# A tenth expert-weight slot laid over half of the h2 rows, which are parked in DRAM and reloaded for the final sum

A Trainium2 kernel in raw Bass, reviewed for correctness before it was run.

## The reference

~~~python
import numpy as np
import jax
import jax.numpy as jnp
def _softmax(x, axis=-1):
    return jax.nn.softmax(x, axis=axis)
def _gelu(x):
    return jax.nn.gelu(x, approximate=True)
def _silu(x):
    return jax.nn.silu(x)
def _sigmoid(x):
    return jax.nn.sigmoid(x)
def _layernorm(x, axis=-1, eps=1e-05):
    m = jnp.mean(x, axis=axis, keepdims=True)
    v = jnp.var(x, axis=axis, keepdims=True)
    return (x - m) / jnp.sqrt(v + eps)
def _scatter_add(tgt, idx, src, axis=0):
    return tgt.at[idx].add(src)
def _segment_sum(src, seg, n):
    return jax.ops.segment_sum(src, seg, n)
kernel_name = 'mk_lm_tower_d1_tok_ids1024_r4_8096b7'
def setup_inputs(seed: int=0):
    np.random.seed(seed)
    _w = jnp.asarray
    def _rec_inputs():
        import jax
        import jax.numpy as jnp
        _rk = jax.random.key(seed)
        x = jax.random.randint(jax.random.fold_in(_rk, 1), (32, 128), 0, 64, jnp.int32)
        return x
    x = _rec_inputs()
    def _L0_tok_setup():
        import jax, jax.numpy as jnp
        import numpy as np
        B, S, E, C, H = (8, 256, 256, 64, 16)
        LN_EPS = 1e-05
        key = jax.random.key(seed)
        ks = jax.random.split(key, 12)
        sc = 0.02
        return {'input_seq': jax.random.randint(ks[0], (B, S), 0, C, dtype=jnp.int64), 'emb_W': jax.random.normal(ks[1], (E, C), jnp.float32) * sc, 'emb_b': jax.random.normal(ks[2], (E,), jnp.float32) * sc, 'Wq': jax.random.normal(ks[3], (E, E), jnp.float32) * sc, 'bq': jax.random.normal(ks[4], (E,), jnp.float32) * sc, 'Wk': jax.random.normal(ks[5], (E, E), jnp.float32) * sc, 'bk': jax.random.normal(ks[6], (E,), jnp.float32) * sc, 'Wv': jax.random.normal(ks[7], (E, E), jnp.float32) * sc, 'bv': jax.random.normal(ks[8], (E,), jnp.float32) * sc, 'Wo': jax.random.normal(ks[9], (E, E), jnp.float32) * sc, 'bo': jax.random.normal(ks[10], (E,), jnp.float32) * sc}
    _L0_tok_all = _L0_tok_setup()
    _L0_tok_in = {k: v for k, v in _L0_tok_all.items() if k in ('emb_W', 'emb_b', 'Wq', 'bq', 'Wk', 'bk', 'Wv', 'bv', 'Wo', 'bo')}
    del _L0_tok_all
    def _L0_attn_setup():
        import jax, jax.numpy as jnp
        import numpy as np
        B, S, HID, NH = (8, 1024, 256, 16)
        D = HID // NH
        LN_EPS = 1e-05
        def _l2norm(a):
            n = jnp.sqrt(jnp.sum(a * a, axis=-1, keepdims=True))
            return a / jnp.maximum(n, 1e-12)
        key = jax.random.key(seed)
        ks = jax.random.split(key, 8)
        s = 0.02
        x = jax.random.normal(ks[0], (B, S, HID), jnp.float32)
        Wq = jax.random.normal(ks[1], (HID, NH * D), jnp.float32) * s
        Wk = jax.random.normal(ks[2], (HID, NH * D), jnp.float32) * s
        Wv = jax.random.normal(ks[3], (HID, NH * D), jnp.float32) * s
        Wbeta = jax.random.normal(ks[4], (HID, NH), jnp.float32) * s
        Wg = jax.random.normal(ks[5], (HID, NH * D), jnp.float32) * s
        Wout = jax.random.normal(ks[6], (NH * D, HID), jnp.float32) * s
        ln_g = jnp.ones((NH * D,), jnp.float32)
        ln_b = jnp.zeros((NH * D,), jnp.float32)
        return {'x': x, 'Wq': Wq, 'Wk': Wk, 'Wv': Wv, 'Wbeta': Wbeta, 'Wg': Wg, 'Wout': Wout, 'ln_g': ln_g, 'ln_b': ln_b}
    _L0_attn_all = _L0_attn_setup()
    _L0_attn_in = {k: v for k, v in _L0_attn_all.items() if k in ('Wq', 'Wk', 'Wv', 'Wbeta', 'Wg', 'Wout', 'ln_g', 'ln_b')}
    del _L0_attn_all
    def _L0_ffn_setup():
        import jax, jax.numpy as jnp
        import numpy as np
        B, S, D, E, H, K = (64, 512, 256, 32, 1024, 8)
        key = jax.random.key(seed)
        k0, k1, k2, k3 = jax.random.split(key, 4)
        x = jax.random.normal(k0, (B, S, D), jnp.float32)
        gate_w = jax.random.normal(k1, (E, D), jnp.float32) * (1.0 / np.sqrt(D))
        gate_b = jnp.zeros((E,), jnp.float32)
        w1 = jax.random.normal(k2, (E, D + 1, H), jnp.float32) * (1.0 / np.sqrt(D + 1))
        w2 = jax.random.normal(k3, (E, H + 1, D), jnp.float32) * (1.0 / np.sqrt(H + 1))
        return {'x': x, 'gate_w': gate_w, 'gate_b': gate_b, 'w1': w1, 'w2': w2}
    _L0_ffn_all = _L0_ffn_setup()
    _L0_ffn_in = {k: v for k, v in _L0_ffn_all.items() if k in ('gate_w', 'gate_b', 'w1', 'w2')}
    del _L0_ffn_all
    return {'x': x, 'L0_tok_emb_W': _L0_tok_in['emb_W'], 'L0_tok_emb_b': _L0_tok_in['emb_b'], 'L0_tok_Wq': _L0_tok_in['Wq'], 'L0_tok_bq': _L0_tok_in['bq'], 'L0_tok_Wk': _L0_tok_in['Wk'], 'L0_tok_bk': _L0_tok_in['bk'], 'L0_tok_Wv': _L0_tok_in['Wv'], 'L0_tok_bv': _L0_tok_in['bv'], 'L0_tok_Wo': _L0_tok_in['Wo'], 'L0_tok_bo': _L0_tok_in['bo'], 'L0_attn_Wq': _L0_attn_in['Wq'], 'L0_attn_Wk': _L0_attn_in['Wk'], 'L0_attn_Wv': _L0_attn_in['Wv'], 'L0_attn_Wbeta': _L0_attn_in['Wbeta'], 'L0_attn_Wg': _L0_attn_in['Wg'], 'L0_attn_Wout': _L0_attn_in['Wout'], 'L0_attn_ln_g': _L0_attn_in['ln_g'], 'L0_attn_ln_b': _L0_attn_in['ln_b'], 'L0_ffn_gate_w': _L0_ffn_in['gate_w'], 'L0_ffn_gate_b': _L0_ffn_in['gate_b'], 'L0_ffn_w1': _L0_ffn_in['w1'], 'L0_ffn_w2': _L0_ffn_in['w2']}
def reference(x, L0_tok_emb_W, L0_tok_emb_b, L0_tok_Wq, L0_tok_bq, L0_tok_Wk, L0_tok_bk, L0_tok_Wv, L0_tok_bv, L0_tok_Wo, L0_tok_bo, L0_attn_Wq, L0_attn_Wk, L0_attn_Wv, L0_attn_Wbeta, L0_attn_Wg, L0_attn_Wout, L0_attn_ln_g, L0_attn_ln_b, L0_ffn_gate_w, L0_ffn_gate_b, L0_ffn_w1, L0_ffn_w2):
    import jax
    import jax.numpy as jnp
    def _L0_tok_ref(input_seq, emb_W, emb_b, Wq, bq, Wk, bk, Wv, bv, Wo, bo):
        import jax, jax.numpy as jnp
        import numpy as np
        B, S, E, C, H = (8, 256, 256, 64, 16)
        LN_EPS = 1e-05
        emb = emb_W.T[input_seq] + emb_b
        b, s, e = emb.shape
        d = e // H
        q = (emb @ Wq.T + bq).reshape(b, s, H, d)
        k = (emb @ Wk.T + bk).reshape(b, s, H, d)
        v = (emb @ Wv.T + bv).reshape(b, s, H, d)
        scores = jnp.einsum('bqhd,bkhd->bhqk', q, k) / jnp.sqrt(jnp.float32(d))
        probs = jax.nn.softmax(scores, axis=-1)
        ctx = jnp.einsum('bhqk,bkhd->bqhd', probs, v).reshape(b, s, e)
        attn_out = ctx @ Wo.T + bo
        y = attn_out + emb
        mu = jnp.mean(y, axis=(1, 2), keepdims=True)
        var = jnp.var(y, axis=(1, 2), keepdims=True)
        return (y - mu) / jnp.sqrt(var + LN_EPS)
    def _L0_attn_ref(x, Wq, Wk, Wv, Wbeta, Wg, Wout, ln_g, ln_b):
        import jax, jax.numpy as jnp
        import numpy as np
        B, S, HID, NH = (8, 1024, 256, 16)
        D = HID // NH
        LN_EPS = 1e-05
        def _l2norm(a):
            n = jnp.sqrt(jnp.sum(a * a, axis=-1, keepdims=True))
            return a / jnp.maximum(n, 1e-12)
        b, s, _ = x.shape
        nh = Wbeta.shape[1]
        d = Wq.shape[1] // nh
        q = _l2norm((x @ Wq).reshape(b, s, nh, d))
        k = _l2norm((x @ Wk).reshape(b, s, nh, d))
        v = (x @ Wv).reshape(b, s, nh, d)
        beta = jax.nn.sigmoid(x @ Wbeta)
        qT = jnp.moveaxis(q, 1, 0)
        kT = jnp.moveaxis(k, 1, 0)
        vT = jnp.moveaxis(v, 1, 0)
        bT = jnp.moveaxis(beta, 1, 0)
        state0 = jnp.zeros((b, nh, d, d), x.dtype)
        def step(state, inp):
            qt, kt, vt, bt = inp
            kk = kt[..., :, None] * kt[..., None, :]
            bb = bt[..., None, None]
            state = state * (1.0 - bb * kk) + bb * (vt[..., :, None] * kt[..., None, :])
            out_t = jnp.einsum('bhij,bhj->bhi', state, qt)
            return (state, out_t)
        _, outs = jax.lax.scan(step, state0, (qT, kT, vT, bT))
        out = jnp.moveaxis(outs, 0, 1).reshape(b, s, nh * d)
        mu = jnp.mean(out, axis=-1, keepdims=True)
        var = jnp.mean((out - mu) ** 2, axis=-1, keepdims=True)
        out = (out - mu) / jnp.sqrt(var + LN_EPS) * ln_g + ln_b
        out = out * jax.nn.silu(x @ Wg)
        return out @ Wout
    def _L0_ffn_ref(x, gate_w, gate_b, w1, w2):
        import jax, jax.numpy as jnp
        import numpy as np
        B, S, D, E, H, K = (64, 512, 256, 32, 1024, 8)
        b, s, d = x.shape
        logits = jnp.einsum('bsd,ed->bse', x, gate_w) + gate_b
        probs = jax.nn.softmax(logits, axis=-2)
        vals_t, idx_t = jax.lax.top_k(probs.transpose(0, 2, 1), K)
        vals = vals_t.transpose(0, 2, 1)
        idx = idx_t.transpose(0, 2, 1)
        flat_idx = idx.reshape(b, K * E)
        tok = jnp.take_along_axis(x, flat_idx[:, :, None], axis=1)
        tok = tok.reshape(b, K, E, d)
        merged = jnp.einsum('bked,bke->bed', tok, vals)
        ones = jnp.ones(merged.shape[:-1] + (1,), merged.dtype)
        h = jnp.einsum('bei,eih->beh', jnp.concatenate([merged, ones], -1), w1)
        h = jax.nn.gelu(h, approximate=False)
        o = jnp.einsum('bej,ejo->beo', jnp.concatenate([h, ones], -1), w2)
        out_tok = jnp.einsum('beo,bke->bkeo', o, vals).reshape(b, K * E, d)
        out = jnp.zeros_like(x).at[jnp.arange(b)[:, None], flat_idx].add(out_tok)
        return out
    h = _L0_tok_ref(x, L0_tok_emb_W, L0_tok_emb_b, L0_tok_Wq, L0_tok_bq, L0_tok_Wk, L0_tok_bk, L0_tok_Wv, L0_tok_bv, L0_tok_Wo, L0_tok_bo)
    h = h + _L0_attn_ref(_layernorm(h, axis=-1), L0_attn_Wq, L0_attn_Wk, L0_attn_Wv, L0_attn_Wbeta, L0_attn_Wg, L0_attn_Wout, L0_attn_ln_g, L0_attn_ln_b)
    h = h + _L0_ffn_ref(_layernorm(h, axis=-1), L0_ffn_gate_w, L0_ffn_gate_b, L0_ffn_w1, L0_ffn_w2)
    return h
_drawn_inputs = setup_inputs
def setup_inputs(seed=0):
    import zlib
    import numpy as np
    out = dict(_drawn_inputs(seed))
    spreads = {'L0_attn_ln_g': (1.0, 0.6), 'L0_attn_ln_b': (0.0, 0.8), 'L0_ffn_gate_b': (0.0, 2.0)}
    factors = {'L0_tok_Wq': 200.0,
     'L0_tok_bq': 200.0,
     'L0_tok_Wk': 200.0,
     'L0_tok_bk': 200.0,
     'L0_ffn_gate_w': 8.0,
     'L0_ffn_w1': 8.0,
     'L0_ffn_w2': 8.0}
    for name, (base, spread) in spreads.items():
        noise = np.random.default_rng([zlib.crc32(name.encode()), seed]).standard_normal(out[name].shape)
        drawn = base * np.exp(spread * noise) if base else spread * noise
        out[name] = jnp.asarray(drawn.astype(out[name].dtype))
    for name, factor in factors.items():
        out[name] = (out[name] * factor).astype(out[name].dtype)
    return out
~~~

## The kernel before

This version passed the check below.

Parts that the change does not touch are left out, as marked.

~~~python
import concourse.bass as bass
from concourse import mybir
from contextlib import ExitStack
F32 = mybir.dt.float32
I32 = mybir.dt.int32
ALU = mybir.AluOpType
ACT = mybir.ActivationFunctionType
AX = mybir.AxisListType
P = 128
B, T = 32, 128
E, C = 256, 64
H, D = 16, 16
X, HID, TOPK = 32, 1024, 8
KT = E // P
PAIRS = B // 2
HP = H // 2
GB = P // H
QB = P // X
QUADS = B // QB
NPROJ = 4 * E + H
HT = HID // P
EPS = 1e-5
BIG = 1e30
START = 16
class Chain:
    def __init__(self, eng, sem):
        self.eng, self.sem, self.base, self.k, self.i, self.per, self.first = eng, sem, 0, 0, None, 0, 0
    def value(self):
        if self.i is None:
            return self.base + self.k
        return self.i * self.per + (self.base + self.k - self.first * self.per)
    def link(self, ins):
        self.k += 1
        ins.then_inc(self.sem, 1)
        self.eng.wait_ge(self.sem, self.value())
    def enter(self, i, per, first=0):
        self.base, self.k, self.i, self.per, self.first = self.base + self.k, 0, i, per, first
# ... lines 38 to 40 left out
def tower(nc, a, out):
    with ExitStack() as life:
        sems = {}
        fresh = []
        def sem(name):
            assert name not in sems, name
            sems[name] = life.enter_context(nc.semaphore(name))
# ... lines 48 to 50 left out
        def sb(ctx, name, shape, dt=F32, side=None):
            return ctx.enter_context(nc.sbuf_tensor(name, shape, dt, **({"side": side} if side else {})))
        def pb(ctx, name, width):
            return ctx.enter_context(nc.psum_tensor(name, [P, width], F32))
# ... lines 55 to 59 left out
        m["rec_out"] = nc.dram_tensor("rec_out", [B, E, T], F32, kind="Internal").ap()
        m["ident"] = sb(life, "ident", [P, P])
        m["mhalf"] = sb(life, "mhalf", [P, PAIRS])
        for name, shape in (("ln_gb", [P, 2, KT]), ("gb", [P, 1])):
            m[name] = sb(life, name, shape)
        pair_tab = sb(life, "pair_tab", [P, PAIRS, 2, E], side="right")
        late = sb(life, "late", [P, QB * HID], side="right")
        misc = sb(life, "misc", [P, HID], side="right")
        m["h_tab"], m["g_tab"] = pair_tab[:, :, 0], pair_tab[:, :, 1]
        m["onehot"] = late[:, 0:PAIRS * T].rearrange("p (r t) -> p r t", t=T)
        m["ao"] = [late[:, PAIRS * T + i * HID:PAIRS * T + (i + 1) * HID].rearrange("p (j k t) -> p j k t", k=KT, t=T)
                   for i in range(2)]
        m["w_out"] = misc[:, 0:KT * E].rearrange("p (k e) -> p k e", k=KT)
# ... lines 73 to 77 left out
        held = life.enter_context(ExitStack())
        m["w_all"] = sb(held, "w_all", [P, KT, NPROJ])
        with ExitStack() as front:
            token_attention(nc, a, m, sem, lambda n, s, d=F32: sb(front, n, s, d))
        m["tab"] = sb(held, "tab", [P, PAIRS, 4, E])
        for name, shape in (("newton", [P, 4 * H]), ("norm2", [P, 2, 2 * H]), ("rnorm", [P, 2, 2 * H]),
                            ("sq", [P, 2, 2 * H, D]), ("beta", [P, PAIRS, H])):
            m[name] = sb(held, name, shape)
        with ExitStack() as front:
            recurrent_inputs(nc, a, m, sem, lambda n, s, d=F32: sb(front, n, s, d))
        with ExitStack() as mid:
            recurrence(nc, a, m, sem, lambda n, s, d=F32: sb(mid, n, s, d), lambda n, w: pb(mid, n, w))
        held.close()
        for name, shape in (("h2", [P, B, E]), ("picked", [P, QUADS, T]), ("merged", [P, KT, X, B]),
                            ("zy", [P, 3 * HID]), ("early", [P, 5, QB, HID])):
            m[name] = sb(life, name, shape)
        rows = pair_tab[:].rearrange("p (s j r) w e -> p s j (r w e)", s=2, j=QB)
        blocks = [[(0, m["early"][:, n])] for n in range(5)] + [[(0, rows[:, n])] for n in range(2)]
        blocks += [[(0, late[:].rearrange("p (j n) -> p j n", j=QB))],
                   [(0, m["zy"][:].rearrange("p (j n) -> p j n", j=QB - 1)), (QB - 1, misc[:].unsqueeze(1))]]
        m["wt"] = Slots(a, blocks, [sem(f"wt_ld{n}") for n in range(len(blocks))])
        m["stored"] = pair_tab[:, 0:PAIRS // 2].rearrange("p r w e -> p (r w e)")
        with ExitStack() as mid:
            recurrent_outputs(nc, a, m, sem, lambda n, s, d=F32: sb(mid, n, s, d))
        with ExitStack() as last:
            experts(nc, a, m, sem, lambda n, s, d=F32: sb(last, n, s, d), out)
def row_statistics(nc, ch, six, mean, var, tmp, eps):
    nc.vector.tensor_tensor(tmp, six[:, :, 1], six[:, :, 4], ALU.subtract)
    nc.vector.tensor_tensor(mean, six[:, :, 1], six[:, :, 4], ALU.add)
    ch.link(nc.vector.tensor_tensor(var, six[:, :, 2], six[:, :, 5], ALU.add))
    nc.vector.scalar_tensor_tensor(tmp, tmp, 0.25, tmp, ALU.mult, ALU.mult)
    nc.vector.tensor_scalar(mean, mean, 0.5, None, ALU.mult)
    ch.link(nc.vector.tensor_scalar(var, var, 1.0 / E, eps, ALU.mult, ALU.add))
    return nc.vector.tensor_tensor(var, var, tmp, ALU.add)
def inverse_root(nc, ch, x, y, t):
    ch.link(nc.vector.tensor_scalar(t.bitcast(I32), x.bitcast(I32), 1, None, ALU.logical_shift_right))
    ch.link(nc.vector.tensor_scalar(y.bitcast(I32), t.bitcast(I32), -1.0, float(0x5F3759DF), ALU.mult, ALU.add))
    for _ in range(3):
        ch.link(nc.vector.scalar_tensor_tensor(t, y, -0.5, y, ALU.mult, ALU.mult))
        ch.link(nc.vector.tensor_tensor(t, t, x, ALU.mult))
        ch.link(nc.vector.scalar_tensor_tensor(y, t, 1.5, y, ALU.add, ALU.mult))
def bcast_rows(vec, parts=P):
    return vec.partition_broadcast(parts)
def token_attention(nc, a, m, sem, sb):
# ... lines 122 to 145 left out
    with ExitStack() as ctx:
        ps = [ctx.enter_context(nc.psum_tensor(f"s_ps{i}", [P, 512], F32)) for i in range(8)]
# ... lines 148 to 152 left out
        s_mm, e_tp, c_dg, c_mm, c1_ok, ln_ok = (sem(n) for n in ("s_mm", "e_tp", "c_dg", "c_mm", "c1_ok", "ln_ok"))
        def weights(eng, n):
            w = ("L0_tok_Wq", "L0_tok_Wk", "L0_tok_Wv", "L0_tok_Wo")[n]
            eng.dma_start(w_nat[:, n], a[w].rearrange("(k p) i -> p k i", p=P)).then_inc(ld_w[n], 16)
        @block.sync
        def _(sp):
# ... lines 159 to 201 left out
        def _(pool):
# ... lines 203 to 221 left out
            pool.wait_ge(id_ok, START + 1)
            nc.gpsimd.tensor_tensor(ident64[:], ident[:, 0:C], ident[:, C:P], ALU.add).then_inc(masks, 1)
            pch.link(nc.gpsimd.memset(m["sel"][:], 0.0))
            for q in range(4):
# ... lines 226 to 309 left out
    with ExitStack() as ctx:
        def sbx(n, s):
            return ctx.enter_context(nc.sbuf_tensor(n, s, F32))
# ... lines 313 to 322 left out
        ps_t = ctx.enter_context(nc.psum_tensor("ps_t", [P, HP * P], F32))
        ps_c = [ctx.enter_context(nc.psum_tensor(f"ps_c{i}", [P, 512], F32)) for i in range(2)]
        ps_y = [ctx.enter_context(nc.psum_tensor(f"ps_y{i}", [P, 512], F32)) for i in range(2)]
        ps_top = ctx.enter_context(nc.psum_tensor("ps_top", [P, 512], F32))
# ... lines 327 to 333 left out
        TURNS = PAIRS // 2
# ... lines 335 to 337 left out
        def turns(work, enter=None):
# ... lines 339 to 341 left out
            for n in range(1, 4):
                work(*pairs(TURNS + (n - 1) // 2, (n - 1) % 2, range(n, 4)))
        def run(eng, work, enter=None, leave=None):
            prefix = turns(work)
            next(prefix)
# ... lines 347 to 365 left out
        def _(pool):
# ... lines 367 to 371 left out
            def partial_sums(i, s):
                p = prob[s][:].rearrange("p (h c) -> p h c", c=C)
                pool.wait_ge(ex_ok[s], START + i + 1)
                pool.wait_ge(rd_ok[s], START + i)
                nc.gpsimd.tensor_tensor(half[s][:], p[:, :, 0:C // 2], p[:, :, C // 2:], ALU.add).then_inc(hf_ok[s], 1)
                if s == 1:
                    return
# ... lines 379 to 497 left out
UN = 8
UNITS = PAIRS * UN
TV = 2 * PAIRS
HB = E // KT // D
IB = 4
UT = 2 * IB * T
def recurrent_inputs(nc, a, m, sem, sb):
# ... lines 505 to 517 left out
    with ExitStack() as ctx:
        def sbx(n, s):
            return ctx.enter_context(nc.sbuf_tensor(n, s, F32))
# ... lines 521 to 523 left out
        ps = [ctx.enter_context(nc.psum_tensor(f"st_ps{i}", [P, 512], F32)) for i in range(2)]
        ps_x = [ctx.enter_context(nc.psum_tensor(f"ps_x{i}", [P, 512], F32)) for i in range(2)]
        ps_qk = [ctx.enter_context(nc.psum_tensor(f"ps_qk{i}", [P, 2 * E], F32)) for i in range(2)]
        ps_vg = [ctx.enter_context(nc.psum_tensor(f"ps_vg{i}", [P, 2 * E], F32)) for i in range(2)]
# ... lines 528 to 533 left out
        TURNS = PAIRS // 2
# ... lines 535 to 538 left out
        def _(dve):
# ... lines 540 to 555 left out
            nc.vector.scalar_tensor_tensor(shift_b[:], mean_b[:], -1.0, rstd[:, 0], ALU.mult, ALU.mult)\
                .then_inc(sh_ok, 1)
            def rows(i, s):
                r = 2 * i + s
                dve.wait_ge(xt_mm[s], START + i)
# ... lines 561 to 692 left out
def recurrence(nc, a, m, sem, sb, pb):
# ... lines 694 to 707 left out
    TURNS = PAIRS // 2
    with ExitStack() as ctx:
# ... lines 710 to 740 left out
        def _(pool):
# ... lines 742 to 750 left out
            def late_updates(i, n):
# ... lines 752 to 755 left out
                nc.gpsimd.tensor_tensor(out, feat, k_feat.rearrange("p (h j) -> p h j", j=D).unsqueeze(1)
                                        .broadcast_to([P, D // 2, HB, D]), ALU.mult).then_inc(t_pool, 1)
            def turn(i, last=False):
                for n in range(2 * UN):
                    readout(i, n)
# ... lines 761 to 767 left out
        def _(act):
# ... lines 769 to 795 left out
            def mirror(i, n):
# ... lines 797 to 799 left out
                nc.scalar.copy(rows[:, D // 2:, :, 0:D // 2],
                               rows[:, 0:D // 2, :, D // 2:].rearrange("p j h i -> p i h j")).then_inc(t_act, 1)
            def turn(i, first=False, last=False):
                for n in range(2 * UN):
                    if n % UN == 1 and not (last and n > UN):
# ... lines 805 to 823 left out
        def _(dve):
# ... lines 825 to 836 left out
            def scan(i, n):
# ... lines 838 to 841 left out
                nc.vector.tensor_tensor_scan(state[n % 4][:], fac[n % 2][:], ps_u[n % 2][:], 0.0, ALU.mult, ALU.add)\
                    .then_inc(sc_ok, 1)
            def turn(i, last=False):
                for n in range(2 * UN):
                    scan(i, n)
# ... lines 847 to 860 left out
        def _(pe):
# ... lines 862 to 867 left out
            def expand(dst, col, stationary, pos):
# ... lines 869 to 873 left out
                return last
            def queries(i, n, opening=False):
                x = Unit(i, n)
                pe.wait_ge(st_ok, START + x.pair + 1)
# ... lines 878 to 881 left out
            def updates(i, n):
# ... lines 883 to 890 left out
                last.then_inc(u_mm, 1)
            def factors(i, n, opening=False):
                x = Unit(i, n)
                if x.block % 2 == 0:
# ... lines 895 to 906 left out
            def sums(i, n):
# ... lines 908 to 915 left out
                last.then_inc(sm_ok, 1)
            def turn(i, first=False, last=False):
                for n in range(2 * UN):
                    if not (last and n == 2 * UN - 1):
# ... lines 920 to 940 left out
def table_views(m, dst, x, which, half):
    rows = slice(half * D // 2, (half + 1) * D // 2)
    feat = m["tab"][:, bass.ds(x.pair, 1), 2 + which, x.k * P:(x.k + 1) * P].rearrange("p o (h i) -> p i (o h)", i=D)
    return (dst[x.k][:, rows].rearrange("p i (h j) -> p i h j", j=D),
            feat[:, rows].unsqueeze(3).broadcast_to([P, D // 2, HB, D]))
def load_output_constants(eng, a, m, done):
    eng.dma_start(m["w_out"][:], a["L0_attn_Wout"].rearrange("(k p) o -> p k o", p=P)).then_inc(done, 16)
    for n, w in enumerate(("L0_attn_ln_g", "L0_attn_ln_b")):
        eng.dma_start(m["ln_gb"][:, n], a[w].rearrange("(k p) -> p k", p=P), allow_slow_non_contiguous=True)\
            .then_inc(done, 16)
    eng.dma_start(m["gw"][:], a["L0_ffn_gate_w"]).then_inc(done, 16)
    for j in range(QB):
        eng.dma_start(m["gb"][j * X:(j + 1) * X], a["L0_ffn_gate_b"].unsqueeze(1)).then_inc(done, 16)
def load_quad(eng, m, i):
    eng.dma_start(m["ao"][i % 2][:].rearrange("p j k t -> p (j k) t"),
                  m["rec_out"][QB * i:QB * (i + 1)].rearrange("b (k p) t -> p (b k) t", p=P)).then_inc(m["o_ld"][i % 2], 16)
def recurrent_outputs(nc, a, m, sem, sb):
    ident, onehot, h_tab, g_tab, mhalf, ao = m["ident"], m["onehot"], m["h_tab"], m["g_tab"], m["mhalf"], m["ao"]
    h2, picked, merged = m["h2"], m["picked"], m["merged"]
    w_out, ln_gb, gw, gb = m["w_out"], m["ln_gb"], m["gw"], m["gb"]
    gw_t = sb("gw_t", [P, KT, X])
# ... lines 962 to 966 left out
    idle = sb("idle", [P, TOPK])
    z = m["zy"][:, 0:HID].rearrange("p (j e) -> p j e", e=E)
    y_t = [m["zy"][:, (i + 1) * HID:(i + 2) * HID].rearrange("p (s k q t) -> p s k q t", s=2, k=KT, q=2)
           for i in range(2)]
    x2 = [sb(f"x2_{i}", [P, QB, E]) for i in range(2)]
# ... lines 972 to 981 left out
    with ExitStack() as ctx:
        ps_a = ctx.enter_context(nc.psum_tensor("pq_a", [P, QB, E], F32))
        ps_z = ctx.enter_context(nc.psum_tensor("pq_z", [P, KT, QB, T], F32))
        ps_h = ctx.enter_context(nc.psum_tensor("pq_h", [P, 2, 512], F32))
        ps_l = ctx.enter_context(nc.psum_tensor("pq_l", [P, 512], F32))
        ps_m = ctx.enter_context(nc.psum_tensor("pq_m", [P, 512], F32))
        names = ("o_gwt", "o_gwt_ok", "o_at", "o_bn", "o_pow", "o_zn", "o_zt", "o_ev", "o_gt", "o_y", "o_h", "o_hc",
                 "o_bn2", "o_pow2", "o_x", "o_xt", "o_xtok", "o_lg", "o_nm", "o_ex", "o_pm", "o_pt", "o_ptok", "o_mm",
                 "o_mmc", "o_mt", "o_mc")
        (o_gwt, o_gwt_ok, o_at, o_bn, o_pow, o_zn, o_zt, o_ev, o_gt, o_y, o_h, o_hc, o_bn2, o_pow2, o_x, o_xt, o_xtok,
         o_lg, o_nm, o_ex, o_pm, o_pt, o_ptok, o_mm, o_mmc, o_mt, o_mc) = (sem(n) for n in names)
        o_ld, o_w, o_st, wt = m["o_ld"], m["o_w"], m["o_st"], m["wt"]
        pch, ch = m["pch"], m["vch"]
        def each_step(work, end=QUADS + 2):
# ... lines 996 to 999 left out
        def _(sp):
            m["start"](sp)
            m["last_store"]()
            for k in range(KT):
                sp.wait_ge(o_st[k], START + 64 * PAIRS)
            def load(q):
                sp.wait_ge(o_at, START + q - 1)
                load_quad(sp, m, q)
            for q in range(2, 4):
                load(q)
            for n in range(2):
                wt.load_all(sp, n)
            load(4)
            for n in range(2, 4):
                wt.load_all(sp, n)
            load(5)
            wt.load_all(sp, 4)
            for q in range(6, QUADS):
                load(q)
            sp.wait_ge(o_h, START + QUADS // 2)
            wt.load_all(sp, 5)
            for j in range(QB):
                sp.wait_ge(o_h, START + QUADS // 2 + j + 1)
                wt.load(sp, 6, j, j + 1)
            for n in range(7, len(wt.blocks)):
                wt.load_all(sp, n)
        @block.gpsimd
        def _(pool):
            def first_root(q):
                pool.wait_ge(o_bn, START + q + 1)
                pool.wait_ge(o_zn, START + q)
                pch.link(nc.gpsimd.tensor_tensor(rs[:, 0], ve[:, 0], mhalf[:, 0:QB], ALU.pow))
                nc.gpsimd.tensor_tensor(shift[:], neg[:], rs[:, 0], ALU.mult).then_inc(o_pow, 1)
            def second_root(q):
                pool.wait_ge(o_bn2, START + q + 1)
                nc.gpsimd.tensor_tensor(rs[:, 1], ve[:, 1], mhalf[:, 0:QB], ALU.pow).then_inc(o_pow2, 1)
            def work(t, live):
                if live(t):
                    second_root(t)
                if live(t + 3):
                    first_root(t + 3)
            each_step(work)
        @block.scalar
        def _(act):
# ... lines 1044 to 1069 left out
            def copy_h2(q):
                act.wait_ge(o_h, START + q + 1)
                nc.scalar.copy(h2[:, QB * q:QB * (q + 1)].rearrange("p j e -> p (j e)"),
                               ps_h[:].rearrange("p s n -> p (s n)")).then_inc(o_hc, 1)
            def scale_rows(q):
                act.wait_ge(o_zt, START + q + 1)
# ... lines 1076 to 1104 left out
        def _(dve):
# ... lines 1106 to 1112 left out
            def input_statistics(q):
# ... lines 1114 to 1116 left out
                nc.vector.tensor_scalar(neg[:], mv[:, 0, :, 0], -1.0, None, ALU.mult)
                nc.vector.tensor_scalar(ve[:, 0], mv[:, 0, :, 1], EPS, None, ALU.add).then_inc(o_bn, 1)
            def h2_statistics(q):
                dve.wait_ge(o_hc, START + q + 1)
                statistics(h2[:, QB * q:QB * (q + 1)], 1)
                nc.vector.tensor_scalar(ve[:, 1], mv[:, 1, :, 1], EPS, None, ALU.add).then_inc(o_bn2, 1)
            def normalise_h2(q):
                dve.wait_ge(o_pow2, START + q + 1)
                dve.wait_ge(o_mm, START + q - 1)
                for j in range(QB):
                    last = nc.vector.tensor_scalar(x2[q % 2][:, j], h2[:, QB * q + j], mv[:, 1, j, 0:1], rs[:, 1, j:j + 1],
                                                   ALU.subtract, ALU.mult)
                last.then_inc(o_x, 1)
            def gate(q):
                dve.wait_ge(o_ev, START + q + 1)
# ... lines 1132 to 1134 left out
            def softmax_input(q):
                dve.wait_ge(o_lg, START + q + 1)
                ch.link(nc.vector.tensor_scalar(lg[:], ps_l[:, 0:T], gb[:, 0:1], None, ALU.add))
                nc.vector.tensor_reduce(nmx[:], lg[:], AX.X, ALU.max, negate=True).then_inc(o_nm, 1)
            def pick(q):
# ... lines 1140 to 1145 left out
                ch.link(nc.vector.match_replace(rep[:], top8[:], pr[:], -1.0))
                nc.vector.scalar_tensor_tensor(picked[:, q], rep[:], 0.0, pr[:], ALU.is_lt, ALU.mult).then_inc(o_pm, 1)
            def work(t, live):
                if live(t + 1):
# ... lines 1150 to 1169 left out
        def _(pe):
# ... lines 1171 to 1189 left out
            def transpose_x2(q):
                pe.wait_ge(o_x, START + q + 1)
                pe.wait_ge(o_ev, START + min(q + 3, QUADS))
                for j in range(QB):
# ... lines 1194 to 1196 left out
            def project(q, half):
# ... lines 1198 to 1203 left out
                for s in range(2):
                    rows = slice(s * C, (s + 1) * C)
                    last = nc.tensor.matmul(ps_h[:, s, cols], onehot[rows, 2 * q + half], h_tab[rows, 2 * q + half],
                                            start=False, stop=True)
                if half == 1:
                    last.then_inc(o_h, 1)
# ... lines 1210 to 1217 left out
            def gates(q):
                pe.wait_ge(o_hc, START + q)
                for k in range(KT):
                    for pp in range(2):
                        for s in range(2):
                            rows = slice(s * C, (s + 1) * C)
                            at = (2 * k + pp) * T
                            last = nc.tensor.matmul(ps_h[:, s, at:at + T], g_tab[rows, 2 * q + pp, k * P:(k + 1) * P],
                                                    onehot[rows, 2 * q + pp], start=True, stop=True)
                last.then_inc(o_gt, 1)
            def transpose_z(q):
# ... lines 1229 to 1234 left out
            def transpose_picks(q):
                pe.wait_ge(o_pm, START + q + 1)
                pe.wait_ge(o_mc, START + q)
                nc.tensor.transpose(ps_m[:, 0:P], picked[:, q], ident[:]).then_inc(o_pt, 1)
            def work(t, live):
                if live(t - 1):
# ... lines 1241 to 1280 left out
class Slots:
    def __init__(self, a, blocks, sems):
        self.a, self.blocks, self.sems = a, blocks, sems
        self.order = expert_halves()
        self.at = {key: n for n, key in enumerate(self.order)}
        self.counts = [START] * len(blocks)
        self.landed = {}
    def source(self, n):
        layer, g, h = self.order[n]
        if layer == 1:
            return self.a["L0_ffn_w1"][QB * g:QB * (g + 1), 0:E].rearrange("x (p k) n -> k p x n", k=KT)[h]
        return self.a["L0_ffn_w2"][QB * g:QB * (g + 1), 0:HID].rearrange("x (p h n) e -> h p x (n e)", h=2, n=HT // 2)[h]
    def block(self, n, j, cols):
        j0, ap = next((j0, ap) for j0, ap in reversed(self.blocks[n % len(self.blocks)]) if j0 <= j)
        return ap[:, j - j0, cols]
    def transfer(self, eng, n, j0, j1, cols=slice(0, HID)):
        first, ap = next((f, ap) for f, ap in reversed(self.blocks[n % len(self.blocks)]) if f <= j0)
        return eng.dma_start(ap[:, j0 - first:j1 - first, cols], self.source(n)[:, j0:j1, cols])
    def load(self, eng, n, j0, j1, cols=slice(0, HID)):
        s = n % len(self.blocks)
        self.counts[s] += 16
        self.landed[n] = self.counts[s]
        self.transfer(eng, n, j0, j1, cols).then_inc(self.sems[s], 16)
    def load_all(self, eng, n):
        starts = [f for f, _ in self.blocks[n % len(self.blocks)]] + [QB]
        for j0, j1 in zip(starts, starts[1:]):
            self.load(eng, n, j0, j1)
    def wait(self, eng, n):
        eng.wait_ge(self.sems[n % len(self.blocks)], self.landed[n])
def experts(nc, a, m, sem, sb, out):
    ident, merged, h2, picked = m["ident"], m["merged"], m["h2"], m["picked"]
    wt, late = m["wt"], m["stored"]
    bias = sb("bias", [2 * X, HID])
    b1, b2 = bias[0:X], bias[X:2 * X, 0:E]
    sel = [sb(f"sel{s}", [2 * X, QB, B]) for s in range(2)]
    hg = sb("hg", [P, HID])
    h_t = sb("h_t", [P, HT, P])
    eo = sb("eo", [P, E])
    at_row, at_expert = sb("at_row", [P, B]), sb("at_expert", [P, X])
    spread = sb("spread", [P, QUADS * P + X])
    oq = late[:, 0:QUADS * E].rearrange("p (q e) -> p q e", e=E)
    last_picks = late[:, QUADS * E:QUADS * (E + T)].rearrange("p (q t) -> p q t", t=T)
    last_rows, by_row, strip = (late[:, lo:lo + n] for lo, n in ((3072, E), (3328, P), (3456, QUADS + X)))
    GROUPS = X // QB
    with ExitStack() as ctx:
        ps = ctx.enter_context(nc.psum_tensor("ps_e", [P, 8, 512], F32))
        ps_s = ps[:, 0:4].rearrange("p n (q e) -> p (n q) e", e=E)
        ps_1 = ps[:, 4:6].rearrange("p n c -> p (n c)")
        ps_t = ps[:, 4:6].rearrange("p n (h q) -> p (n h) q", q=P)
        ps_2 = ps[:, 6].rearrange("p (s e) -> p s e", e=E)
        ps_p = ps[:, 7, 0:E]
        ps_q = [ps[:, 4 * s:4 * s + 4] for s in range(2)]
        block = ctx.enter_context(nc.Block())
        wbias, wt_done, sel_ok, h1_mm, gl, ht, htok, eo_ok = (
            sem(n) for n in ("wbias", "wt_done", "sel_ok", "h1_mm", "gl", "ht", "htok", "eo_ok"))
        row_ok, sp_mm, pick_mm, rows_mm, f_mm, f_add = (
            sem(n) for n in ("row_ok", "sp_mm", "pick_mm", "rows_mm", "z_mm", "z_add"))
        f_out = [sem(f"z_out{s}") for s in range(2)]
        SPREAD, STRIP, PICKS, SUMS, ROWS = range(START + 1, START + 6)
        dst = out.rearrange("(s q p) t e -> q s t p e", s=2, p=2)
        def after(eng, layer, g, h):
            eng.wait_ge(wt_done, START + wt.at[layer, g, h] + 1)
        def store_rows(eng, s):
            for q in range(QUADS):
                eng.wait_ge(f_add, START + q + 1)
                eng.dma_start(dst[q, s], h2[:, QB * q + 2 * s:QB * q + 2 * s + 2]).then_inc(f_out[s], 16)
            eng.wait_ge(f_out[s], START + 16 * QUADS)
        @block.scalar
        def _(act):
            def selections(g):
                if g > 1:
                    after(act, 2, g - 2, 1)
                for lo in (0, X):
                    last = nc.scalar.copy(sel[g % 2][lo:lo + X], ident[lo:lo + X, lo + QB * g:lo + QB * (g + 1)]
                                          .unsqueeze(2).broadcast_to([X, QB, B]))
                last.then_inc(sel_ok, 1)
            def hidden(g):
                act.wait_ge(h1_mm, START + g + 1)
                act.wait_ge(ht, START + 2 * g)
                nc.scalar.activation(hg[:], ps_1, ACT.Gelu).then_inc(gl, 1)
            act.dma_start(b1, a["L0_ffn_w1"][:, E]).then_inc(wbias, 16)
            act.dma_start(b2, a["L0_ffn_w2"][:, HID]).then_inc(wbias, 16)
            selections(0)
            selections(1)
            nc.scalar.preload_act_table(ACT.Gelu)
            for g in range(GROUPS):
                hidden(g)
                if g + 2 < GROUPS:
                    selections(g + 2)
            store_rows(act, 1)
        @block.sync
        def _(sp):
            m["start"](sp)
            for n in range(len(wt.blocks), len(wt.order)):
                sp.wait_ge(wt_done, START + n - len(wt.blocks) + 1)
                wt.load_all(sp, n)
            store_rows(sp, 0)
        @block.vector
        def _(dve):
            ch = m["vch"]
            blocks = ident[:].rearrange("p (x b) -> p x b", b=B)
            nc.vector.memset(at_expert[:], 0.0)
            nc.vector.memset(spread[:, QUADS * P:], 0.0)
            ch.link(nc.vector.reduce_sum(at_row[:], blocks.rearrange("p x b -> p b x"), AX.X))
            ch.link(nc.vector.reduce_sum(at_expert[:, X - QB:X], blocks, AX.X))
            nc.vector.tensor_tensor(spread[:, 0:QUADS * P].rearrange("p (q j x) -> p q j x", q=QUADS, j=QB),
                                    at_row[:].rearrange("p (q j) -> p q j", j=QB).unsqueeze(3)
                                    .broadcast_to([P, QUADS, QB, X]),
                                    at_expert[:].unsqueeze(1).unsqueeze(1).broadcast_to([P, QUADS, QB, X]), ALU.mult)\
                .then_inc(row_ok, 1)
            def hidden(g, h):
                dve.wait_ge(ht, START + 2 * g + h + 1)
                half = slice(h * HT // 2, (h + 1) * HT // 2)
                nc.vector.tensor_copy(h_t[:, half], ps_t[:, half]).then_inc(htok, 1)
            def results(g):
                after(dve, 2, g, 1)
                if g > 0:
                    dve.wait_ge(sp_mm, START + g)
                nc.vector.tensor_copy(eo[:], ps_2[:, g % 2]).then_inc(eo_ok, 1)
            for g in range(GROUPS):
                for h in range(2):
                    hidden(g, h)
                if g == GROUPS - 1:
                    dve.wait_ge(sp_mm, START + GROUPS - 1)
                    nc.vector.tensor_copy(oq, ps_s).then_inc(row_ok, 1)
                results(g)
                if g == GROUPS - 3:
                    ch.link(nc.vector.memset(strip, 0.0))
                    nc.vector.tensor_copy(by_row, ident[:].rearrange("p (n j) -> p j n", j=QB))
                    nc.vector.tensor_copy(strip.rearrange("p (x q) -> p q x", q=QUADS)[:, QUADS - 1, 0:QB],
                                          at_row[:, X - QB:X]).then_inc(row_ok, 1)
                    dve.wait_ge(pick_mm, START + 1)
                    nc.vector.tensor_copy(last_picks, ps_t).then_inc(row_ok, 1)
            dve.wait_ge(rows_mm, START + 1)
            nc.vector.tensor_copy(last_rows, ps_p).then_inc(row_ok, 1)
            for q in range(QUADS):
                dve.wait_ge(f_mm, START + q + 1)
                rows = h2[:, QB * q:QB * (q + 1)]
                nc.vector.tensor_tensor(rows, ps_q[q % 2][:, :, 0:E], rows, ALU.add).then_inc(f_add, 1)
        @block.tensor
        def _(pe):
            def first_layer(g):
                if g > 0:
                    pe.wait_ge(htok, START + 2 * g)
                for k in range(KT):
                    n_half = wt.at[1, g, k]
                    wt.wait(pe, n_half)
                    for n in range(2):
                        cols = slice(n * 512, (n + 1) * 512)
                        for j in range(QB):
                            last = nc.tensor.matmul(ps_1[j * B:(j + 1) * B, cols], merged[:, k, QB * g + j],
                                                    wt.block(n_half, j, cols), start=k == 0, stop=False,
                                                    skip_group_check=True)
                    last.then_inc(wt_done, 1)
                if g == 0:
                    pe.wait_ge(wbias, START + 32)
                pe.wait_ge(sel_ok, START + g + 1)
                for n in range(2):
                    cols = slice(n * 512, (n + 1) * 512)
                    last = nc.tensor.matmul(ps_1[:, cols], sel[g % 2][0:X].rearrange("x j b -> x (j b)"), b1[:, cols],
                                            start=False, stop=True, skip_group_check=True)
                last.then_inc(h1_mm, 1)
            def transpose_hidden(g):
# ... lines 1444 to 1448 left out
            def second_layer(g):
                if g > 1:
                    pe.wait_ge(eo_ok, START + g - 1)
                nc.tensor.matmul(ps_2[:, g % 2], sel[g % 2][X:2 * X].rearrange("x j b -> x (j b)"), b2,
                                 start=True, stop=False, skip_group_check=True)
                for n in range(HT):
                    h, at = divmod(n, HT // 2)
                    n_half = wt.at[2, g, h]
                    if at == 0:
                        wt.wait(pe, n_half)
                        pe.wait_ge(htok, START + 2 * g + h + 1)
                    for j in range(QB):
                        last = nc.tensor.matmul(ps_2[j * B:(j + 1) * B, g % 2], h_t[:, n, j * B:(j + 1) * B],
                                                wt.block(n_half, j, slice(at * E, (at + 1) * E)),
                                                start=False, stop=n == HT - 1, skip_group_check=True)
                    if at == HT // 2 - 1:
                        last.then_inc(wt_done, 1)
# ... lines 1466 to 1471 left out
                                            skip_group_check=True)
                last.then_inc(sp_mm, 1)
            def picks_of_last():
                pe.wait_ge(row_ok, STRIP)
                for q in range(QUADS):
                    at = QUADS - 1 - q
                    for j in range(QB):
                        rows = slice(j * X, (j + 1) * X)
                        last = nc.tensor.matmul(ps_t[rows, q], strip[rows, at:at + X], picked[rows, q],
                                                start=True, stop=True)
                last.then_inc(pick_mm, 1)
                pe.wait_ge(row_ok, PICKS)
            def rows_of_last():
                pe.wait_ge(eo_ok, START + GROUPS)
                for j in range(QB):
                    last = nc.tensor.matmul(ps_p[j * X:(j + 1) * X], by_row[:, j * X:(j + 1) * X], eo[:],
                                            start=True, stop=True)
                last.then_inc(rows_mm, 1)
            def output_stored(q):
                if q > 1:
                    pe.wait_ge(f_add, START + q - 1)
                for j in range(QB):
                    rows = slice(j * X, (j + 1) * X)
                    nc.tensor.matmul(ps_q[q % 2][:, j, 0:E], picked[rows, q], oq[rows, q], start=True, stop=False)
            def output_last(q):
                for j in range(QB):
                    rows = slice(j * X, (j + 1) * X)
                    last = nc.tensor.matmul(ps_q[q % 2][:, j, 0:E], last_picks[rows, q], last_rows[rows],
                                            start=False, stop=True)
                last.then_inc(f_mm, 1)
            for g in range(GROUPS):
                first_layer(g)
                if g > 0:
                    spread_rows(g - 1)
                transpose_hidden(g)
                second_layer(g)
                if g == GROUPS - 3:
                    picks_of_last()
            pe.wait_ge(row_ok, SUMS)
            output_stored(0)
            rows_of_last()
            pe.wait_ge(row_ok, ROWS)
            output_last(0)
            for q in range(1, QUADS):
                output_stored(q)
                output_last(q)
_INS = ["x", "L0_tok_emb_W", "L0_tok_emb_b", "L0_tok_Wq", "L0_tok_bq", "L0_tok_Wk", "L0_tok_bk", "L0_tok_Wv",
        "L0_tok_bv", "L0_tok_Wo", "L0_tok_bo", "L0_attn_Wq", "L0_attn_Wk", "L0_attn_Wv", "L0_attn_Wbeta",
        "L0_attn_Wg", "L0_attn_Wout", "L0_attn_ln_g", "L0_attn_ln_b", "L0_ffn_gate_w", "L0_ffn_gate_b",
        "L0_ffn_w1", "L0_ffn_w2"]
def kernel(**inputs):
# ... lines 1523 to 1525 left out
    from concourse.bass_utils import run_bass_kernel_spmd as _run
    nc = _bacc.Bacc("TRN2", target_bir_lowering=False, num_devices=1)
    arrays, args = {}, {}
    for name in _INS:
        v = _np.ascontiguousarray(inputs[name])
        arrays[f"in_{name}"] = v
        args[name] = nc.dram_tensor(f"in_{name}", v.shape, _mybir.dt.from_np(v.dtype), kind="ExternalInput").ap()
    out = nc.dram_tensor("out_dram", (B, T, E), _mybir.dt.float32, kind="ExternalOutput").ap()
# ... lines 1534 to 1537 left out
~~~

## The change

The expert phase streams 32 weight halves through a ring of SBUF slots, and one more slot lets more of them be fetched ahead. The first 16 batch rows of `h2` are not needed between the row normalisation and the final addition, so they are saved to the DRAM tensor `h2_keep0` and their space becomes slot 7. After the weight stream the rows are loaded back. The final pass runs in the order `FINAL`, quads 4 to 7 first, so that the reload is hidden. The scratch area `stored` moves to `early[:, 2]`, a slot that is retired by the time it is needed.

~~~diff
--- before.py
+++ after.py
@@ -92,12 +92,17 @@
                             ("zy", [P, 3 * HID]), ("early", [P, 5, QB, HID])):
             m[name] = sb(life, name, shape)
         rows = pair_tab[:].rearrange("p (s j r) w e -> p s j (r w e)", s=2, j=QB)
         blocks = [[(0, m["early"][:, n])] for n in range(5)] + [[(0, rows[:, n])] for n in range(2)]
+        m["kept"] = [m["h2"][:, B // 2 * i:B // 2 * (i + 1)].rearrange("p (j r) e -> p j (r e)", j=QB) for i in range(1)]
+        m["h2_keep"] = [nc.dram_tensor(f"h2_keep{i}", [QB, P, HID], F32, kind="Internal").ap().rearrange("j p n -> p j n")
+                        for i in range(1)]
+        m["h2_st"], m["h2_ld"] = ([sem(f"{w}{i}") for i in range(1)] for w in ("h2_st", "h2_ld"))
+        blocks += [[(0, m["kept"][0])]]
         blocks += [[(0, late[:].rearrange("p (j n) -> p j n", j=QB))],
                    [(0, m["zy"][:].rearrange("p (j n) -> p j n", j=QB - 1)), (QB - 1, misc[:].unsqueeze(1))]]
         m["wt"] = Slots(a, blocks, [sem(f"wt_ld{n}") for n in range(len(blocks))])
-        m["stored"] = pair_tab[:, 0:PAIRS // 2].rearrange("p r w e -> p (r w e)")
+        m["stored"] = m["early"][:, 2].rearrange("p j n -> p (j n)")
         with ExitStack() as mid:
             recurrent_outputs(nc, a, m, sem, lambda n, s, d=F32: sb(mid, n, s, d))
         with ExitStack() as last:
             experts(nc, a, m, sem, lambda n, s, d=F32: sb(last, n, s, d), out)
@@ -1015,14 +1020,23 @@
             load(5)
             wt.load_all(sp, 4)
             for q in range(6, QUADS):
                 load(q)
+            def keep_rows(i):
+                sp.wait_ge(o_hc, START + QUADS // 2 * (i + 1))
+                sp.dma_start(m["h2_keep"][i], m["kept"][i]).then_inc(m["h2_st"][i], 16)
+            def load_over_rows(i):
+                sp.wait_ge(o_x, START + QUADS // 2 * (i + 1))
+                sp.wait_ge(m["h2_st"][i], START + 16)
+                wt.load_all(sp, (7, 10)[i])
             sp.wait_ge(o_h, START + QUADS // 2)
             wt.load_all(sp, 5)
+            keep_rows(0)
+            load_over_rows(0)
             for j in range(QB):
                 sp.wait_ge(o_h, START + QUADS // 2 + j + 1)
                 wt.load(sp, 6, j, j + 1)
-            for n in range(7, len(wt.blocks)):
+            for n in (8, 9):
                 wt.load_all(sp, n)
         @block.gpsimd
         def _(pool):
             def first_root(q):
@@ -1321,8 +1335,9 @@
     oq = late[:, 0:QUADS * E].rearrange("p (q e) -> p q e", e=E)
     last_picks = late[:, QUADS * E:QUADS * (E + T)].rearrange("p (q t) -> p q t", t=T)
     last_rows, by_row, strip = (late[:, lo:lo + n] for lo, n in ((3072, E), (3328, P), (3456, QUADS + X)))
     GROUPS = X // QB
+    FINAL = [(q + QUADS // 2) % QUADS for q in range(QUADS)]
     with ExitStack() as ctx:
         ps = ctx.enter_context(nc.psum_tensor("ps_e", [P, 8, 512], F32))
         ps_s = ps[:, 0:4].rearrange("p n (q e) -> p (n q) e", e=E)
         ps_1 = ps[:, 4:6].rearrange("p n c -> p (n c)")
@@ -1340,10 +1355,10 @@
         dst = out.rearrange("(s q p) t e -> q s t p e", s=2, p=2)
         def after(eng, layer, g, h):
             eng.wait_ge(wt_done, START + wt.at[layer, g, h] + 1)
         def store_rows(eng, s):
-            for q in range(QUADS):
-                eng.wait_ge(f_add, START + q + 1)
+            for n, q in enumerate(FINAL):
+                eng.wait_ge(f_add, START + n + 1)
                 eng.dma_start(dst[q, s], h2[:, QB * q + 2 * s:QB * q + 2 * s + 2]).then_inc(f_out[s], 16)
             eng.wait_ge(f_out[s], START + 16 * QUADS)
         @block.scalar
         def _(act):
@@ -1373,8 +1388,10 @@
             m["start"](sp)
             for n in range(len(wt.blocks), len(wt.order)):
                 sp.wait_ge(wt_done, START + n - len(wt.blocks) + 1)
                 wt.load_all(sp, n)
+            wt.wait(sp, len(wt.order) - 1)
+            sp.dma_start(m["kept"][0], m["h2_keep"][0]).then_inc(m["h2_ld"][0], 16)
             store_rows(sp, 0)
         @block.vector
         def _(dve):
             ch = m["vch"]
@@ -1412,12 +1429,14 @@
                     dve.wait_ge(pick_mm, START + 1)
                     nc.vector.tensor_copy(last_picks, ps_t).then_inc(row_ok, 1)
             dve.wait_ge(rows_mm, START + 1)
             nc.vector.tensor_copy(last_rows, ps_p).then_inc(row_ok, 1)
-            for q in range(QUADS):
-                dve.wait_ge(f_mm, START + q + 1)
+            for n, q in enumerate(FINAL):
+                dve.wait_ge(f_mm, START + n + 1)
+                if n == QUADS // 2:
+                    dve.wait_ge(m["h2_ld"][0], START + 16)
                 rows = h2[:, QB * q:QB * (q + 1)]
-                nc.vector.tensor_tensor(rows, ps_q[q % 2][:, :, 0:E], rows, ALU.add).then_inc(f_add, 1)
+                nc.vector.tensor_tensor(rows, ps_q[n % 2][:, :, 0:E], rows, ALU.add).then_inc(f_add, 1)
         @block.tensor
         def _(pe):
             def first_layer(g):
                 if g > 0:
@@ -1486,18 +1505,20 @@
                 for j in range(QB):
                     last = nc.tensor.matmul(ps_p[j * X:(j + 1) * X], by_row[:, j * X:(j + 1) * X], eo[:],
                                             start=True, stop=True)
                 last.then_inc(rows_mm, 1)
-            def output_stored(q):
-                if q > 1:
-                    pe.wait_ge(f_add, START + q - 1)
+            def output_stored(n):
+                q = FINAL[n]
+                if n > 1:
+                    pe.wait_ge(f_add, START + n - 1)
                 for j in range(QB):
                     rows = slice(j * X, (j + 1) * X)
-                    nc.tensor.matmul(ps_q[q % 2][:, j, 0:E], picked[rows, q], oq[rows, q], start=True, stop=False)
-            def output_last(q):
+                    nc.tensor.matmul(ps_q[n % 2][:, j, 0:E], picked[rows, q], oq[rows, q], start=True, stop=False)
+            def output_last(n):
+                q = FINAL[n]
                 for j in range(QB):
                     rows = slice(j * X, (j + 1) * X)
-                    last = nc.tensor.matmul(ps_q[q % 2][:, j, 0:E], last_picks[rows, q], last_rows[rows],
+                    last = nc.tensor.matmul(ps_q[n % 2][:, j, 0:E], last_picks[rows, q], last_rows[rows],
                                             start=False, stop=True)
                 last.then_inc(f_mm, 1)
             for g in range(GROUPS):
                 first_layer(g)
~~~

## The check

The check is the build for the chip, then a run in the instruction-level simulator with its race detector on. The run must end, and the outputs must be finite and agree with the reference within bounds. The ways it can end:

A. it passes
B. a data race: two accesses to the same memory (SBUF, PSUM or DRAM) that nothing orders, a PSUM bank conflict among them
C. a semaphore race: a wait that different increments can meet, or an increment or clear that is not ordered with a wait and can change what the wait sees
D. deadlock or hang: instructions wait on each other for ever, whether the build finds the cycle, the simulator stops, or the run times out
E. NaN or inf turns up in an output or on the way
F. wrong values: finite, but they differ from the reference by more than the check allows
G. a read of memory that was never written or still holds another tile's data, or an access out of bounds
H. the build refuses the kernel: no space, an operand or instruction that the hardware rules do not allow, or a check of the builder such as low-precision accumulation
I. the chip stops the program with an error

## The review, before the run

**Slot arithmetic.** PE consumes the halves as `first_layer(g)` then `second_layer(g)`, and each half increments `wt_done` once. Half n is therefore 4g + 2(layer-1) + h, for n = 0..31. With ten blocks, slot 7 (`kept[0]`) holds n = 7, 17 and 27. Slot 2 holds 2, 12 and 22, and slot 1 holds 1, 11, 21 and 31.

**Scratch move.** The first write to `stored` follows `results(5)`, which waits for `wt_done` START+24. Half 22, the last in slot 2, is consumed by then, and no half 32 exists. The views end at column 3496 of 4096. Safe. The old place, slot 5, would still have to serve n = 25, so the move was needed.

**Saving the rows.** `keep_rows(0)` waits for `o_hc` START+4, so ACT has written quads 0 to 3. `load_over_rows(0)` waits for `o_x` START+4, after DVE's last read of those rows in `normalise_h2`. It also waits for `h2_st` START+16, so the store has finished. Safe. All quad loads are issued before these waits, so no engine waits on SP in a cycle. The loads of 8 and 9 still follow `o_h` START+8, as the `late` and `zy` loads did.

**Ring reuse in `experts`.** `sp.wait_ge(wt_done, START + n - len(wt.blocks) + 1)` frees the right slot for n = 10..31. The landed counts follow the load calls, including two DMAs per load in slot 9. Safe.

**Final pass.** PE, DVE and both stores use `FINAL[n]` for data and n for counts and `ps_q[n % 2]`. PE's wait on `f_add` START+n-1 protects the bank group. DVE waits for `h2_ld` START+16 at n = 4, the first quad from the reloaded half. Safe.

**Reload: the least trusted place.** SP runs:

`wt.wait(sp, len(wt.order) - 1)`
`sp.dma_start(m["kept"][0], m["h2_keep"][0])`

The wait is on slot 1's load semaphore at `landed[31]`. It shows that half 31 has arrived in SBUF and says nothing about what PE has consumed. SP's strongest wait on PE is the one for n = 31, `wt_done` >= START+22, which covers halves 0 to 21.

The reload overwrites slot 7, which holds half 27, that is layer 2, g = 6, h = 1. PE reads it in `second_layer(6)` and only then raises `wt_done` to START+28. Between START+22 and START+28 lie six halves that SP never waits for. PE's own `wt.wait` for half 31 orders PE after that load, and gives SP nothing back.

If the weight stream is the bottleneck, half 27 may usually be consumed before half 31 lands, so values can look right. That is timing and not order. If PE falls behind, the 16 rows replace weights still to be multiplied.

A wait for `wt_done` START+28 before the reload would close the gap.

**Other suspicions closed.** `kept[0]` and `h2_keep0` are both [128, 4, 1024] fp32. No SBUF is added, and three semaphores are. The DRAM read follows the wait on `h2_st`. `h2_st0` and `h2_ld0` each have one increment of 16 after the start value. The arithmetic is unchanged apart from quad order.

The unordered pair is PE's matmul reads of half 27 in slot 7 and SP's reload into the same bytes. A race detector that follows semaphores should report it whichever comes first in simulated time.

Chances: A 0.09, B 0.82, C 0.01, D 0.01, E 0.01, F 0.03, G 0.01, H 0.015, I 0.005.

Forecast: B

## The result

The version failed with a data race.

~~~text
RaceCondition: Single-core race (core 0)
WRITE(h2) without proper synchronization with prior op READ(h2) which is PE instruction #4090, but this WRITE is only synchronized with PE instructions through #3955. The current op is SDMA packets on HWDGE queue of SP (qSPDynamicHW) engines 0,1,2,3,4,5,6,7,8,9,10,11,12,13,14,15 (#194 on engine 0).
Prior Instruction I-6129 :  PE Matmult wait:S[htok]>=30 out=[dt.float32@ps_e_set+3072:[[4096, 32], [1, 256]]] in=[dt.float32@h2_set:[[8192, 128], [1, 256]], dt.float32@h_t_set+512:[[1024, 128], [1, 32]]] start_tensor_calc=False stop_tensor_calc=False tile_size=(128, 32) tile_position=(0, 0) 
Current Instruction I-5459 :  SP DMACopy wait:S[wt_ld1]>=80 out=[dt.float32@h2_set:[[8192, 128], [1024, 4], [1, 1024]]] in=[dt.float32@h2_keep0_set:[[1024, 128], [131072, 4], [1, 1024]]] queue=qSPDynamicHW mode=Copy oob_is_err=True cce_op=AluOpType.bypass single_packet=False ant_dge_precooked=True  update:S[h2_ld0]+=16
~~~

## The repair

A later version passed the same check. Against the failing version:

~~~diff
--- before.py
+++ after.py
@@ -1313,18 +1313,20 @@
     def load(self, eng, n, j0, j1, cols=slice(0, HID)):
         s = n % len(self.blocks)
         self.counts[s] += 16
         self.landed[n] = self.counts[s]
         self.transfer(eng, n, j0, j1, cols).then_inc(self.sems[s], 16)
     def load_all(self, eng, n):
         starts = [f for f, _ in self.blocks[n % len(self.blocks)]] + [QB]
         for j0, j1 in zip(starts, starts[1:]):
             self.load(eng, n, j0, j1)
+    def last_in(self, s):
+        return max(n for n in self.landed if n % len(self.blocks) == s)
     def wait(self, eng, n):
         eng.wait_ge(self.sems[n % len(self.blocks)], self.landed[n])
 def experts(nc, a, m, sem, sb, out):
     ident, merged, h2, picked = m["ident"], m["merged"], m["h2"], m["picked"]
     wt, late = m["wt"], m["stored"]
     bias = sb("bias", [2 * X, HID])
     b1, b2 = bias[0:X], bias[X:2 * X, 0:E]
     sel = [sb(f"sel{s}", [2 * X, QB, B]) for s in range(2)]
     hg = sb("hg", [P, HID])
@@ -1384,18 +1386,19 @@
                     selections(g + 2)
             store_rows(act, 1)
         @block.sync
         def _(sp):
             m["start"](sp)
             for n in range(len(wt.blocks), len(wt.order)):
                 sp.wait_ge(wt_done, START + n - len(wt.blocks) + 1)
                 wt.load_all(sp, n)
             wt.wait(sp, len(wt.order) - 1)
+            sp.wait_ge(wt_done, START + wt.last_in(7) + 1)
             sp.dma_start(m["kept"][0], m["h2_keep"][0]).then_inc(m["h2_ld"][0], 16)
             store_rows(sp, 0)
         @block.vector
         def _(dve):
             ch = m["vch"]
             blocks = ident[:].rearrange("p (x b) -> p x b", b=B)
             nc.vector.memset(at_expert[:], 0.0)
             nc.vector.memset(spread[:, QUADS * P:], 0.0)
             ch.link(nc.vector.reduce_sum(at_row[:], blocks.rearrange("p x b -> p b x"), AX.X))
~~~

## Which parts matter

Each of these was run through the same check:

- only the part of the repair at lines 1322 to 1322 (from `def wait(self, eng, n):`) of the failing version: failed with a data race, as before

## Why

**The fault.** After the weight ring ends, SP puts the saved rows back over slot 7:

`wt.wait(sp, len(wt.order) - 1)`
`sp.dma_start(m["kept"][0], m["h2_keep"][0])`

The wait reads the load semaphore of the slot that holds half 31. It proves that half 31 has arrived. It says nothing about what PE has read, and it concerns a different slot from the one being overwritten.

**What SP knew about PE.** SP's last wait on PE is the loop line `sp.wait_ge(wt_done, START + n - len(wt.blocks) + 1)` at n = 31. That is `wt_done` >= START+22, which covers halves 0 to 21. Slot 7 takes halves 7, 17 and 27, and half 27 is outside that range.

**The message, matched to the code.**

- The write waits on `wt_ld1` >= 80. Slot 1 holds halves 1, 11, 21 and 31, so its count is 16 + 4·16 = 80. This is the `wt.wait` line.
- The read waits on `htok` >= 30. In `second_layer` that is START + 2g + h + 1, so g = 6 and h = 1.
- The read's output `ps_e`+3072 is bank 6 with g % 2 = 0. Its `h_t`+512 is n = 4, the first column block of h = 1, and offset 0 of `h2` is j = 0. It is therefore the first matmul on half 4·6 + 2 + 1 = 27.
- PE raises `wt_done` to START+28 only on the last matmul of that half.

The detector saw PE's read #4090, while the write was ordered only after #3955. The count between the two cannot be made exactly, because `spread_rows` and `transpose_hidden` are partly or wholly left out. The direction agrees with the gap between START+22 and START+28.

**The repair.** The line that removes the race is:

`sp.wait_ge(wt_done, START + wt.last_in(7) + 1)`

The helper takes the largest n in `landed` with n % 10 == 7, which is 27. SP's block fills `landed` before this line, so the wait is START+28. Half 27's increment sits on its last matmul, so all reads of slot 7 are complete when the reload starts.

It also orders the reload after the load of half 27, because PE waits for that load with `wt.wait(pe, n_half)` before reading. This is a real ordering edge, so it cures the race and does not merely quiet the checker.

The method `last_in` by itself changes nothing: the run with only that part failed as before. It matters only as the source of the number. Writing START + 28 directly should serve equally (not run). The older `wt.wait` line stays in the repair and is not what protects slot 7. Whether it could be dropped was not run.

**Not settled.** The message names a read that came before the write in the simulated run. It does not show that any weight was overwritten early or that any output was wrong. Whether the checker would also have objected to the reload against the load of half 27 is not shown, since the run stopped at the first race.

## On a chip

It could do harm on a chip: if PE lags behind the weight stream, the reload replaces expert weights with `h2` rows while `second_layer(6)` still multiplies them, and the outputs can be wrong, with nothing in the kernel to report it. This rests on the code, which has no edge from PE's reads of half 27 to the reload (SP's last wait on PE covers halves 0 to 21), and on the Trainium skill's page "Trainium Architecture — The Big Picture", which calls unsynchronised access to the same memory a real hazard. How often the timing would go wrong was not run.

## The review in hindsight

The review was right, and it named the exact pair. The deciding step was asking what each SP wait proves: "It shows that half 31 has arrived in SBUF and says nothing about what PE has consumed." It then set SP's strongest wait on PE, START+22, against the START+28 needed for half 27 in slot 7.

The half numbering depends on `expert_halves()`, which is not printed, and the review inferred it from PE's loop order. The tool's `htok` >= 30 and `wt_ld1` >= 80 agree with that inference. The wait it proposed, `wt_done` START+28, is the value the repair computes.

## What to carry to other kernels

When a ring slot is handed back to another use, find the last item that lived in that slot and check that the overwriting queue waits for every reader of it. A load semaphore at its full count shows that data has arrived; it does not show that anyone has read it. A ring loop like this one waits, before it loads item n, for the consumer of item n minus the ring length, so when the loop ends it has not waited for the consumer of any slot's final occupant. Work out that index with numbers and compare it with the strongest wait the overwriting queue has made on the reading engine.
